# A change to a kernel

A Trainium2 kernel in Tile for eight cores. Each change is traced through the code before it is run; then its result is given, and at the end why.

## The inputs

From the reference program:

~~~python
kernel_name = 'mk_seq_postln_d1_jaxref_r8_03d467'
~~~

The reference program's inputs, by name, type and shape, before any split over the cores:

~~~text
L0_attn_x: bfloat16 [1, 2048, 128]
L0_attn_W_in: bfloat16 [784, 128]
L0_attn_dt_W: bfloat16 [16, 16]
L0_attn_dt_b: bfloat16 [16]
L0_attn_A_log: bfloat16 [16]
L0_attn_D_param: bfloat16 [16]
L0_attn_W_out: bfloat16 [128, 128]
L0_attn_norm_w: bfloat16 [128]
L0_ffn_keys: bfloat16 [16, 128]
L0_ffn_w1: bfloat16 [16, 512, 128]
L0_ffn_b1: bfloat16 [16, 512]
L0_ffn_w2: bfloat16 [16, 128, 512]
L0_ffn_b2: bfloat16 [16, 128]
L0_ffn_rw: bfloat16 [16, 128]
L0_ffn_rb: bfloat16 [16]
~~~

## The kernel

This version passes the check below.

~~~python
import math
import numpy as np
import ml_dtypes
from concourse import mybir
import concourse.bass as bass
BF = mybir.dt.bfloat16
F32 = mybir.dt.float32
ACTF = mybir.ActivationFunctionType
ALU = mybir.AluOpType
AX = mybir.AxisListType
SH = ("core_a", "core_b", "hbm")
def input_shard_spec():
    return {
        "L0_attn_x": (None, SH, None),
        "L0_ffn_w1": (SH, None, None),
        "L0_ffn_w2": (SH, None, None),
        "L0_ffn_b1": (SH, None),
    }
def _consts():
    k = np.arange(128)[:, None]
    t = np.arange(128)[None, :]
    same = (k // 64) == (t // 64)
    i64 = np.arange(64)[None, :]
    ident = (k == t).astype(np.float32)
    tst = (same & (k > t)).astype(np.float32)
    tst128 = (k > t).astype(np.float32)
    ublk = (same & (k <= t)).astype(np.float32)
    cent = ident - 1.0 / 128
    mneg = np.where(i64 < (k % 64), -30000.0, 0.0).astype(np.float32)
    tri = ((k % 64) <= i64).astype(np.float32)
    bd = ((k // 16) == (i64 // 8)).astype(np.float32)
    lo = (k[:, 0] < 64).astype(np.float32)
    on, ze = np.ones(128, np.float32), np.zeros(128, np.float32)
    ind = np.stack([lo, on, on, on, ze, ze, ze, lo, on, lo], 1)
    cb = np.concatenate([tst, tst128, ublk, cent, mneg, tri, bd, ind], 1).astype(ml_dtypes.bfloat16)
    pres = ident.copy()
    pres[:, 127] = -1.0
    pres[127, :] = 0.0
    nh = np.full((128, 2), -0.5, np.float32)
    cf = np.concatenate([ident, pres, nh], 1).astype(np.float32)
    return cb, cf
def kernel(tc, ins, outs):
    nc = tc.nc
    V, S, P, T = nc.vector, nc.scalar, nc.gpsimd, nc.tensor
    x_d, win_d, dtw_d = ins["L0_attn_x"], ins["L0_attn_W_in"], ins["L0_attn_dt_W"]
    cb_np, cf_np = _consts()
    cb_d = nc.inline_tensor(cb_np, name="cbk")
    cf_d = nc.inline_tensor(cf_np, name="cfk")
    G = [list(range(8))]
    pid = V.partition_id()
    C128 = 1.0 / math.sqrt(128.0)
    with tc.sbuf_pool(name="sb", bufs=1) as sb, tc.psum_pool(name="ps", bufs=1) as ps, \
            tc.sbuf_pool(name="sh", bufs=3) as shp, tc.manual_schedule():
        def st(shape, dt, name):
            return sb.tile(shape, dt, name=name)
        def bk(k, dt=F32):
            return ps.tile([128, 512 if dt == F32 else 1024], dt, name="b%d" % k, tag="b%d" % k)
        xb = st([128, 2, 128], BF, "xb")
        wn = st([128, 6, 128], BF, "wn")
        wl = st([16, 128], BF, "wl")
        dtw = st([16, 16], BF, "dtw")
        cb = st([128, 714], BF, "cb")
        cf = st([128, 258], F32, "cf")
        wo = st([128, 128], BF, "wo")
        dtb = st([1, 16], BF, "dtb")
        ad = st([1, 32], BF, "ad")
        nw = st([128, 1], BF, "nw")
        keys = st([16, 128], BF, "keys")
        rw = st([16, 128], BF, "rw")
        rb = st([16, 1], BF, "rb")
        b2 = st([16, 128], BF, "b2")
        w1n = st([128, 2, 512], BF, "w1n")
        w2n = st([128, 2, 512], BF, "w2n")
        b1 = st([128, 2, 4], BF, "b1")
        ident = st([128, 128], BF, "ident")
        ones = st([128, 512], BF, "ones")
        wall = st([128, 2, 8, 1024], BF, "wall")
        wmine = st([128, 2, 1024], BF, "wmine")
        rx = st([128, 9, 18], F32, "rx")
        tx = st([128, 18], F32, "tx")
        gout = st([128, 8, 256], BF, "gout")
        fin = st([128, 256], BF, "fin")
        u1 = st([128, 2, 132], F32, "u1")
        acc = st([128, 2, 132], F32, "acc")
        xpb = st([128, 2, 128], BF, "xpb")
        xpf = st([128, 2, 128], F32, "xpf")
        wTe = st([128, 256], BF, "wTe")
        wTo = st([128, 256], BF, "wTo")
        nc.sync.dma_start(out=xb[:], in_=x_d[0].rearrange("(t p) d -> p t d", p=128))
        S.dma_start(out=dtw[:], in_=dtw_d[:, :])
        nc.sync.dma_start(out=wn[:, 0:4], in_=win_d[0:512].rearrange("(t p) d -> p t d", p=128))
        S.dma_start(out=wl[:], in_=win_d[768:784])
        S.dma_start(out=dtb[:], in_=ins["L0_attn_dt_b"][:].unsqueeze(0))
        V.memset(ones[:], 1.0)
        P.memset(ident[:], 0.0)
        P.affine_select(out=ident[:], in_=ident[:], compare_op=ALU.not_equal, fill=1.0, base=0, pattern=[[-1, 128]], channel_multiplier=1)
        P.dma_start(out=ad[:, 0:16], in_=ins["L0_attn_A_log"][:].unsqueeze(0))
        P.dma_start(out=ad[:, 16:32], in_=ins["L0_attn_D_param"][:].unsqueeze(0))
        nc.sync.dma_start(out=cb[:], in_=cb_d[:, :])
        nc.sync.dma_start(out=wn[:, 4:6], in_=win_d[512:768].rearrange("(t p) d -> p t d", p=128))
        nc.sync.dma_start(out=w1n[:], in_=ins["L0_ffn_w1"].rearrange("e (p t) d -> p e (t d)", p=128))
        nc.sync.dma_start(out=w2n[:], in_=ins["L0_ffn_w2"].rearrange("e d f -> d e f"))
        nc.sync.dma_start(out=b1[:], in_=ins["L0_ffn_b1"].rearrange("e (p t) -> p e t", p=128))
        nc.sync.dma_start(out=wo[:], in_=ins["L0_attn_W_out"][:, :])
        nc.sync.dma_start(out=nw[:], in_=ins["L0_attn_norm_w"][:].unsqueeze(1))
        nc.sync.dma_start(out=cf[:], in_=cf_d[:, :])
        nc.sync.dma_start(out=keys[:], in_=ins["L0_ffn_keys"][:, :])
        nc.sync.dma_start(out=rw[:], in_=ins["L0_ffn_rw"][:, :])
        nc.sync.dma_start(out=rb[:], in_=ins["L0_ffn_rb"][:].unsqueeze(1))
        nc.sync.dma_start(out=b2[:], in_=ins["L0_ffn_b2"][:, :])
        S.preload_act_table_set("natural_log_exp_and_others")
        tst, tst128, ublk, cent = (cb[:, 128 * j:128 * (j + 1)] for j in range(4))
        mneg, tri, bdm = (cb[:, 512 + 64 * j:512 + 64 * (j + 1)] for j in range(3))
        ind = [cb[:, 704 + 5 * t:709 + 5 * t] for t in range(2)]
        identf, pres = cf[:, 0:128], cf[:, 128:256]
        nhalf = cf[:, 256:258]
        V.memset(wTe[:], 0.0)
        V.memset(wTo[:], 0.0)
        V.memset(rx[:, 0, :], 0.0)
        V.memset(u1[:, :, 128:129], math.sqrt(128e-5))
        V.memset(acc[:, :, 128:129], math.sqrt(128e-5))
        V.memset(xpb[:, :, 127:128], 1.0)
        V.memset(xpf[:, :, 127:128], 1.0)
        def busy(t_, n, w=128):
            for _ in range(n):
                T.matmul(t_[:, 0:w], ones[:, 0:128], ones[:, 0:w], start=True, stop=True)
        scr = bk(1)
        busy(scr, 4, 512)
        xt = bk(0, BF)
        for t in range(2):
            T.transpose(xt[:, 128 * t:128 * (t + 1)], xb[:, t, :], ident[:])
        xT = st([128, 256], BF, "xT")
        V.tensor_copy(xT[:], xt[:, 0:256])
        xt2 = bk(2, BF)
        T.transpose(xt2[:16, 0:16], dtw[:], ident[:16, :16])
        dtwT = st([16, 16], BF, "dtwT")
        V.tensor_copy(dtwT[:], xt2[:16, 0:16])
        busy(scr, 2)
        dp = bk(3)
        T.matmul(dp[:, 0:16], wl[:], dtwT[:], start=True, stop=True)
        wdt = st([128, 16], BF, "wdt")
        V.tensor_copy(wdt[:], dp[:, 0:16])
        dp = bk(7)
        dtp = dp[:, 0:32]
        bc = bk(4)
        for t in range(2):
            T.matmul(dtp[:, 16 * t:16 * t + 16], ones[0:1, 0:128], dtb[:], start=True, stop=False)
            T.matmul(dtp[:, 16 * t:16 * t + 16], xT[:, 128 * t:128 * t + 128], wdt[:], start=False, stop=True)
        na = st([128, 32], F32, "na")
        S.activation(na[:], dtp, ACTF.Abs)
        ee = st([128, 32], F32, "ee")
        S.activation(ee[:], na[:], ACTF.Exp, scale=-1.0)
        ll = st([128, 32], F32, "ll")
        S.activation(ll[:], ee[:], ACTF.Ln, bias=1.0)
        w0p = bk(5, BF)
        for j in range(4):
            T.transpose(w0p[:, 128 * j:128 * (j + 1)], wn[:, j, :], ident[:])
        T.matmul(bc[:, 0:32], ones[0:1, 0:128], ad[:], start=True, stop=True)
        wT = st([128, 512], BF, "wT")
        posA = st([128, 16], F32, "posA")
        S.activation(posA[:], bc[:, 0:16], ACTF.Exp)
        V.tensor_copy(wT[:], w0p[:, 0:512])
        dt = st([128, 32], F32, "dt")
        V.scalar_tensor_tensor(dt[:], dtp, 0.0, ll[:], ALU.max, ALU.add)
        dA = st([128, 2, 16], BF, "dA")
        V.scalar_tensor_tensor(dA[:], dt[:].rearrange("p (t h) -> p t h", t=2), -1.0,
                               posA[:].unsqueeze(1).to_broadcast([128, 2, 16]), ALU.mult, ALU.mult)
        dAf = dA[:].rearrange("p t h -> p (t h)")
        Db = st([128, 16], F32, "Db")
        S.copy(Db[:], bc[:, 16:32])
        nat = [bk(1), bk(2)]
        for t in range(2):
            T.matmul(nat[t][:], xT[:, 128 * t:128 * t + 128], wT[:], start=True, stop=True)
        bnat = st([128, 2, 256], BF, "bnat")
        S.copy(bnat[:, 0], nat[0][:, 256:512])
        o1 = bk(4)
        T.matmul(o1[:, 0:16], tst128, dA[:, 0], start=True, stop=False)
        T.matmul(o1[:, 0:16], ones[:, 0:128], dA[:, 1], start=False, stop=True)
        T.matmul(o1[:, 16:48], tst128, dAf, start=True, stop=True)
        T.matmul(o1[:, 48:80], tst, dAf, start=True, stop=True)
        dAr = st([128, 2, 16, 16], BF, "dAr")
        for t in range(2):
            P.tensor_copy(dAr[:, t], dA[:, t, :].unsqueeze(2).to_broadcast([128, 16, 16]))
        def rep(t, g):
            return dAr[:, t, 8 * g:8 * g + 8, :].rearrange("p h n -> p (h n)")
        w1p = bk(6, BF)
        for j in range(2):
            T.transpose(w1p[:, 128 * j:128 * (j + 1)], wn[:, 4 + j, :], ident[:])
        cwv = w1p[:, 0:256].rearrange("p (h n) -> p h n", n=16)
        wev = wTe[:].rearrange("p (h n) -> p h n", n=16)
        wov = wTo[:].rearrange("p (h n) -> p h n", n=16)
        dp2 = bk(7)
        for g in range(2):
            for t in range(2):
                T.matmul(dp2[:, 5 * g:5 * g + 5], rep(t, g), ind[t], start=(t == 0), stop=(t == 1))
        clp = bk(3)
        for g in range(2):
            for t in range(2):
                T.matmul(clp[:, 256 * g + 128 * t:256 * g + 128 * t + 128], rep(t, g), ublk, start=True, stop=True)
        de = st([128, 5, 16], F32, "de")
        S.activation(de[:].rearrange("p v h -> p (v h)"), o1[:, 0:80], ACTF.Exp)
        S.copy(bnat[:, 1], nat[1][:, 256:512])
        dec = st([128, 2, 5], F32, "dec")
        dpv = dp2[:, 0:10].rearrange("p (g c) -> p g c", g=2)
        S.activation(tx[:, 0:2], dpv[:, :, 3], ACTF.Exp)
        S.activation(dec[:], dpv, ACTF.Exp)
        R = st([128, 2, 4, 4, 64], BF, "R")
        def mkR(eng, t, a):
            hd = dA[:, t, :].rearrange("p (g a r) -> p a g r", g=2, a=4)[:, a]
            eng.tensor_tensor(R[:, t, a].rearrange("p (g r) i -> p g r i", g=2), tri.unsqueeze(1).unsqueeze(1).to_broadcast([128, 2, 2, 64]),
                              hd.unsqueeze(3).to_broadcast([128, 2, 2, 64]), ALU.mult)
        mkR(V, 0, 0)
        for a in range(3):
            mkR(P, 1, a)
        sc = st([128, 5, 16], F32, "sc")
        dtv = dt[:].rearrange("p (t h) -> p t h", t=2)
        V.tensor_tensor(sc[:, 0:1], de[:, 0:1], dtv[:, 0:1], ALU.mult)
        V.tensor_tensor(sc[:, 1:5].rearrange("p (s t) h -> p s t h", s=2), de[:, 1:5].rearrange("p (s t) h -> p s t h", s=2),
                        dtv.unsqueeze(1).to_broadcast([128, 2, 2, 16]), ALU.mult)
        wx = [st([128, 128], BF, f"wx{j}") for j in range(5)]
        def mkwx(eng, out, src, scal):
            eng.tensor_tensor(out.rearrange("p (h q) -> p h q", h=16), src.rearrange("p (h q) -> p h q", h=16),
                              scal.unsqueeze(2).to_broadcast([128, 16, 8]), ALU.mult)
        mkwx(V, wx[0][:], nat[0][:, 0:128], sc[:, 0])
        mkwx(V, wx[2][:], nat[1][:, 0:128], sc[:, 2])
        el = st([128, 2, 256], BF, "el")
        S.activation(el[:].rearrange("p g t -> p (g t)"), clp[:], ACTF.Exp)
        sp = bk(0)
        for g in range(2):
            for i, (t, v) in enumerate([(0, 0), (1, 2)]):
                T.matmul(sp[:, 64 * g:64 * g + 64], bnat[:, t, 128 * g:128 * g + 128], wx[v][:, 64 * g:64 * g + 64], start=(i == 0), stop=(i == 1))
        V.tensor_copy(wev[:, 0::2], cwv[:, 0::2])
        V.tensor_copy(wov[:, 1::2], cwv[:, 1::2])
        tm = st([128, 2, 64], F32, "tm")
        V.tensor_tensor(tm[:], sp[:, 0:128].rearrange("p (g c) -> p g c", g=2), bdm.unsqueeze(1).to_broadcast([128, 2, 64]), ALU.mult)
        V.tensor_reduce(tx[:, 2:18].rearrange("p (g q) -> p g q", g=2), tm[:].rearrange("p g (h q) -> p g q h", h=8), axis=AX.X, op=ALU.add)
        cctx = tc.collective(replica_groups=G, shared_outs=[wall[:], rx[:], gout[:]], sems=4)
        cc = cctx.__enter__()
        n1 = cc.remote_dma_broadcast_einops(rx[:, 1:9, :], tx[:], remote_sem=cc.sems[1], repeat="R p f -> S p R f")
        cc.wait_inc(cc.sems[1], n1, acquire=[rx[:]])
        bp = bk(4)
        for g in range(2):
            T.matmul(bp[:, 256 * g:256 * g + 256], wT[:, 256 + 128 * g:256 + 128 * g + 128], xT[:], start=True, stop=True)
        bt = st([128, 2, 256], BF, "bt")
        S.copy(bt[:].rearrange("p g t -> p (g t)"), bp[:])
        cm = st([128, 2, 2, 256], BF, "cm")
        cq = [bk(6), bk(7)]
        for q, w_ in enumerate([wTe, wTo]):
            for g in range(2):
                T.matmul(cq[q][:, 256 * g:256 * g + 256], w_[:, 128 * g:128 * g + 128], xT[:], start=True, stop=True)
            S.copy(cm[:, q].rearrange("p g t -> p (g t)"), cq[q][:])
        xz = st([128, 2, 256], BF, "xz")
        mkR(V, 0, 1)
        mkwx(V, wx[1][:], nat[0][:, 0:128], sc[:, 1])
        mkwx(V, wx[3][:], nat[0][:, 0:128], sc[:, 3])
        mkwx(V, wx[4][:], nat[1][:, 0:128], sc[:, 4])
        for t in range(2):
            S.copy(xz[:, t], nat[t][:, 0:256])
        mkR(V, 0, 2)
        mkR(V, 0, 3)
        mkR(P, 1, 3)
        wx0 = st([128, 2, 128], BF, "wx0")
        for t in range(2):
            mkwx(P, wx0[:, t], xz[:, t, 0:128], dtv[:, t])
        wTD = st([128, 128], BF, "wTD")
        mkwx(P, wTD[:], wT[:, 0:128], Db[:])
        lp = bk(5)
        for g in range(2):
            gs = slice(64 * g, 64 * g + 64)
            T.matmul(lp[:, 128 + 64 * g:192 + 64 * g], bnat[:, 0, 128 * g:128 * g + 128], wx[1][:, gs], start=True, stop=True)
        for g in range(2):
            gs = slice(64 * g, 64 * g + 64)
            T.matmul(lp[:, 64 * g:64 + 64 * g], bnat[0:64, 0, 128 * g:128 * g + 128], wx[3][0:64, gs], start=True, stop=True)
            T.matmul(lp[:, 256 + 64 * g:320 + 64 * g], bnat[0:64, 1, 128 * g:128 * g + 128], wx[4][0:64, gs], start=True, stop=True)
        clo = st([128, 2, 256], BF, "clo")
        cco = st([128, 2, 256], BF, "cco")
        hb = st([128, 4, 2, 64], BF, "hb")
        Sx, Ls, cbs = [], [], []
        def decay(a, k):
            d = bk(k)
            T.matmul(d[:], ident[:], mneg.unsqueeze(1).to_broadcast([128, 8, 64]), start=True, stop=False)
            for t in range(2):
                T.matmul(d[:, 256 * t:256 * t + 256], tst, R[:, t, a].rearrange("p h i -> p (h i)"), start=False, stop=(t == 1))
            L = st([128, 512], BF, f"L{a}")
            S.activation(L[:], d[:], ACTF.Exp)
            Ls.append(L)
        def scores(a, k):
            d = bk(k)
            for t in range(2):
                for c in range(2):
                    for g in range(2):
                        tok = 128 * t + 64 * c
                        T.matmul(d[64 * c:64 * c + 64, 256 * t + 128 * g:256 * t + 128 * g + 128],
                                 bt[32 * a:32 * a + 32, g, tok:tok + 64], cm[32 * a:32 * a + 32, :, g, tok:tok + 64],
                                 start=True, stop=True)
            cbs.append(d)
        def smul(a):
            s_ = st([128, 512], BF, f"S{a}")
            V.tensor_tensor(s_[:], cbs[a][:], Ls[a][:], ALU.mult)
            Sx.append(s_)
        cfull = bk(0)
        for g in range(2):
            for q, w_ in enumerate([wTe, wTo]):
                T.matmul(cfull[:, 256 * g:256 * g + 256], w_[:, 128 * g:128 * g + 128], xT[:], start=(q == 0), stop=(q == 1))
        decay(0, 3)
        V.tensor_tensor(hb[:, 0:3].rearrange("p c g q -> p (c g) q"), lp[:, 0:384].rearrange("p (k q) -> p k q", q=64),
                        bdm.unsqueeze(1).to_broadcast([128, 6, 64]), ALU.mult)
        V.tensor_tensor(clo[:].rearrange("p g t -> p (g t)"), cfull[:], el[:].rearrange("p g t -> p (g t)"), ALU.mult)
        P.tensor_copy(cco[:, :, 0:64], clo[:, :, 0:64])
        for g in range(2):
            P.tensor_tensor(cco[:, g, 64:256].rearrange("p (c i) -> p c i", c=3), clo[:, g, 64:256].rearrange("p (c i) -> p c i", c=3),
                            dec[:, g, 0:3].unsqueeze(2).to_broadcast([128, 3, 64]), ALU.mult)
        decay(1, 1)
        scores(0, 4)
        decay(2, 6)
        scores(1, 2)
        smul(0)
        for g in range(2):
            V.scalar_tensor_tensor(hb[:, 3, g], hb[:, 1, g], dec[:, g, 4:5], hb[:, 2, g], ALU.mult, ALU.add)
        decay(3, 3)
        scores(2, 7)
        smul(1)
        scores(3, 4)
        smul(2)
        smul(3)
        yp = bk(5)
        sk = dict(skip_group_check=True)
        for t in range(2):
            T.matmul(yp[:, 128 * t:128 * t + 128], xT[:, 128 * t:128 * t + 128], wTD[:], start=(t == 0), stop=False, **sk)
        for c in range(1, 4):
            t, q = divmod(c, 2)
            for g in range(2):
                T.matmul(yp[64 * q:64 * q + 64, 128 * t + 64 * g:128 * t + 64 * g + 64], clo[:, g, 64 * c:64 * c + 64], hb[:, [0, 1, 3][c - 1], g, :],
                         start=False, stop=False, **sk)
        for a in range(4):
            for t in range(2):
                for q in range(2):
                    for g in range(2):
                        for r in range(2):
                            h = 8 * g + 2 * a + r
                            off = 256 * t + 128 * g + 64 * r
                            T.matmul(yp[64 * q:64 * q + 64, 128 * t + 8 * h:128 * t + 8 * h + 8],
                                     Sx[a][64 * q:64 * q + 64, off:off + 64], wx0[64 * q:64 * q + 64, t, 8 * h:8 * h + 8],
                                     start=False, stop=False, **sk)
        sa = st([128, 2, 8, 9], F32, "sa")
        sT = st([128, 16, 9], F32, "sT")
        sH = st([128, 16, 9], F32, "sH")
        P.tensor_copy(sa[:], rx[:, :, 0:2].rearrange("p r g -> p g r").unsqueeze(2).to_broadcast([128, 2, 8, 9]))
        P.tensor_copy(sT[:], rx[:, :, 2:18].rearrange("p q c -> p c q"))
        V.tensor_tensor_scan(sH[:].rearrange("p c q -> p (c q)"), sa[:].rearrange("p g c q -> p (g c q)"), sT[:].rearrange("p c q -> p (c q)"), 0.0, ALU.mult, ALU.add)
        hin = st([128, 2, 64], BF, "hin")
        hsel = st([128, 16], F32, "hsel")
        V.tensor_copy(hsel[:].unsqueeze(2), sH[:, :, bass.ds(pid, 1)])
        V.tensor_tensor(hin[:].rearrange("p g (h q) -> p g h q", h=8), bdm.rearrange("p (h q) -> p h q", h=8).unsqueeze(1).to_broadcast([128, 2, 8, 8]),
                        hsel[:].rearrange("p (g q) -> p g q", g=2).unsqueeze(2).to_broadcast([128, 2, 8, 8]), ALU.mult)
        for t in range(2):
            for g in range(2):
                T.matmul(yp[:, 128 * t + 64 * g:128 * t + 64 * g + 64], cco[:, g, 128 * t:128 * t + 128], hin[:, g, :], start=False, stop=(t == 1 and g == 1), **sk)
        S.preload_act_table_set("gelu_and_others")
        th = st([128, 2, 128], F32, "th")
        S.activation(th[:], xz[:, :, 128:256], ACTF.Tanh, scale=0.5)
        nwf = st([128, 1], F32, "nwf")
        V.tensor_scalar(nwf[:], nw[:], 0.5, None, ALU.mult)
        sz = st([128, 2, 128], F32, "sz")
        V.scalar_tensor_tensor(sz[:], th[:], 1.0, xz[:, :, 128:256], ALU.add, ALU.mult)
        wop, xcp = bk(1), bk(2)
        T.matmul(wop[:, 0:128], wo[:], cent, start=True, stop=True)
        for t in range(2):
            T.matmul(xcp[:, 128 * t:128 * t + 128], xT[:, 128 * t:128 * t + 128], cent, start=True, stop=True)
        woT = st([128, 128], BF, "woT")
        S.activation(woT[:], wop[:, 0:128], ACTF.Copy, scale=nwf[:])
        xc = st([128, 2, 128], F32, "xc")
        S.copy(xc[:].rearrange("p t d -> p (t d)"), xcp[:, 0:256])
        y2 = st([128, 2, 128], BF, "y2")
        yT = st([128, 2, 128], BF, "yT")
        yt = bk(0, BF)
        sq = st([128, 2, 132], F32, "sq")
        ms = st([128, 2], F32, "ms")
        ms2 = st([128, 2], F32, "ms2")
        rr = st([128, 2], F32, "rr")
        ss = st([128, 2], F32, "ss")
        rs = st([128, 2], F32, "rs")
        for t in range(2):
            S.activation(sq[:, t, 0:128], yp[:, 128 * t:128 * t + 128], ACTF.Square, scale=C128, accum_out=ms[:, t:t + 1])
        for t in range(2):
            V.tensor_tensor(y2[:, t], yp[:, 128 * t:128 * t + 128], sz[:, t], ALU.mult)
        V.tensor_scalar(ms2[:], ms[:], 1e-6, None, ALU.add)
        P.tensor_tensor(rr[:], ms2[:], nhalf, ALU.pow)
        for t in range(2):
            T.transpose(yt[:, 128 * t:128 * t + 128], y2[:, t], ident[:])
        V.tensor_copy(yT[:].rearrange("p t d -> p (t d)"), yt[:, 0:256])
        ao = [bk(1), bk(2)]
        for t in range(2):
            T.matmul(ao[t][:, 0:128], yT[:, t], woT[:], start=True, stop=True)
        for t in range(2):
            V.scalar_tensor_tensor(u1[:, t, 0:128], ao[t][:, 0:128], rr[:, t:t + 1], xc[:, t], ALU.mult, ALU.add)
            S.activation(sq[:, t, 0:129], u1[:, t, 0:129], ACTF.Square, scale=C128, accum_out=ss[:, t:t + 1])
            P.tensor_tensor(rs[:, t:t + 1], ss[:, t:t + 1], nhalf[:, 0:1], ALU.pow)
        for t in range(2):
            V.tensor_scalar(xpb[:, t, 0:127], u1[:, t, 0:127], rs[:, t:t + 1], None, ALU.mult)
        for t in range(2):
            V.tensor_scalar(xpf[:, t, 0:127], u1[:, t, 0:127], rs[:, t:t + 1], None, ALU.mult)
        def prep(e, k):
            w127 = st([128, 4], BF, f"w127{e}")
            w1v = w1n[:, e].rearrange("p (t d) -> p t d", t=4)
            P.tensor_scalar(w127[:], w1v[:, :, 127], -1.0, None, ALU.mult)
            P.tensor_copy(w1v[:, :, 127], b1[:, e])
            hw = [bk(k), bk(k + 1)]
            for t in range(4):
                T.matmul(hw[0][:, 128 * t:128 * t + 128], w1v[:, t], ident[:], start=True, stop=False, **sk)
                T.matmul(hw[0][0:127, 128 * t:128 * t + 128], w127[:, t:t + 1].to_broadcast([128, 127]), ident[:], start=False, stop=True, **sk)
            for t in range(4):
                T.matmul(hw[1][:, 128 * t:128 * t + 128], w2n[:, e, t:512:4], cent, start=True, stop=True)
            S.copy(wmine[:, e, 0:512], hw[0][:])
            S.copy(wmine[:, e, 512:1024], hw[1][:])
        for e in range(2):
            prep(e, [6, 3][e])
            n = cc.remote_dma_broadcast_einops(wall[:, e], wmine[:, e], remote_sem=cc.sems[[0, 2][e]], repeat="R p f -> S p R f")
            cc.wait_inc(cc.sems[[0, 2][e]], n, acquire=[wall[:, e]])
        k2 = st([16, 128], F32, "k2")
        V.scalar_tensor_tensor(k2[:], keys[:], 2.0, rw[:], ALU.mult, ALU.add)
        ksq = st([16, 128], F32, "ksq")
        nk = st([16, 1], F32, "nk")
        S.activation(ksq[:], keys[:], ACTF.Square, accum_out=nk[:])
        k3 = st([16, 128], F32, "k3")
        V.tensor_scalar(k3[:], k2[:], k2[:, 127:128], None, ALU.subtract)
        V.tensor_tensor(k3[:, 127:128], rb[:], nk[:], ALU.subtract)
        b2m = st([16, 1], F32, "b2m")
        b2c = st([16, 128], BF, "b2c")
        V.tensor_reduce(b2m[:], b2[:], axis=AX.X, op=ALU.add)
        V.tensor_scalar(b2m[:], b2m[:], 1.0 / 128, None, ALU.mult)
        V.tensor_scalar(b2c[:], b2[:], b2m[:], None, ALU.subtract)
        o1 = bk(0)
        T.transpose(o1[:, 0:16], k3[:], identf[:16, :16])
        kT = st([128, 16], F32, "kT")
        V.tensor_copy(kT[:], o1[:, 0:16])
        xfbp = bk(5, BF)
        for t in range(2):
            T.transpose(xfbp[:, 128 * t:128 * t + 128], xpb[:, t], ident[:])
        xfb = st([128, 256], BF, "xfb")
        V.tensor_copy(xfb[:], xfbp[:, 0:256])
        order = [(s, r) for s in range(2) for r in range(8)]
        hid = {}
        def mm1(i):
            s, r = order[i]
            hs = shp.tile([128, 1024], BF, name="hs")
            for u in range(2):
                hp = bk([1, 3, 6][i % 3] + u)
                for t in range(2):
                    f = 128 * (2 * u + t)
                    T.matmul(hp[:, 256 * t:256 * t + 256], wall[:, s, r, f:f + 128], xfb[:], start=True, stop=True)
                S.activation(hs[:, 512 * u:512 * u + 512], hp[:], ACTF.Gelu)
            hid[i] = hs
        gate = st([128, 2, 16], F32, "gate")
        def mm2(i):
            s, r = order[i]
            e = 2 * r + s
            op = bk([0, 5][i % 2])
            hv = hid[i][:].rearrange("f (t p j) -> f t j p", t=4, j=2)
            for j in range(2):
                for t in range(4):
                    T.matmul(op[:, 128 * j:128 * j + 128], hv[:, t, j], wall[:, s, r, 512 + 128 * t:512 + 128 * t + 128], start=(t == 0), stop=(t == 3))
            for j in range(2):
                V.scalar_tensor_tensor(acc[:, j, 0:128], op[:, 128 * j:128 * j + 128], gate[:, j, e:e + 1], acc[:, j, 0:128], ALU.mult, ALU.add)
        mm1(0)
        xfp = bk(0)
        for t in range(2):
            T.transpose(xfp[:, 128 * t:128 * t + 128], xpf[:, t, :], identf)
        xff = st([128, 256], F32, "xff")
        V.tensor_copy(xff[:], xfp[:, 0:256])
        xsel = xff[:].rearrange("d (p j) -> d j p", j=2)
        mm1(1)
        lg_ps = bk(5)
        for j in range(2):
            T.matmul(lg_ps[:, 16 * j:16 * j + 16], xsel[:, j], kT[:], start=True, stop=True)
        lg = st([128, 2, 16], F32, "lg")
        V.tensor_copy(lg[:].rearrange("p j e -> p (j e)"), lg_ps[:, 0:32])
        m8 = st([128, 2, 8], F32, "m8")
        for j in range(2):
            V.max(m8[:, j], lg[:, j])
        hm = st([128, 2], F32, "hm")
        V.tensor_scalar(hm[:], m8[:, :, 0], -0.5, None, ALU.mult)
        tg = st([128, 2, 16], F32, "tg")
        for j in range(2):
            S.activation(tg[:, j], lg[:, j], ACTF.Tanh, scale=0.5, bias=hm[:, j:j + 1])
        mk = st([128, 2, 16], F32, "mk")
        V.tensor_tensor(mk[:], lg[:], m8[:, :, 3:4].to_broadcast([128, 2, 16]), ALU.is_ge)
        den = st([128, 2, 16], F32, "den")
        V.tensor_scalar(den[:], tg[:], -1.0, 1.0, ALU.mult, ALU.add)
        num = st([128, 2, 16], F32, "num")
        V.scalar_tensor_tensor(num[:], tg[:], 1.0, mk[:], ALU.add, ALU.mult)
        rec = st([128, 2, 16], F32, "rec")
        V.reciprocal(rec[:], den[:])
        gu = st([128, 2, 16], F32, "gu")
        V.tensor_tensor(gu[:], num[:], rec[:], ALU.mult)
        gsum = st([128, 2], F32, "gsum")
        V.tensor_reduce(gsum[:], gu[:], axis=AX.X, op=ALU.add)
        gr = st([128, 2], F32, "gr")
        V.reciprocal(gr[:], gsum[:])
        V.tensor_tensor(gate[:], gu[:], gr[:].unsqueeze(2).to_broadcast([128, 2, 16]), ALU.mult)
        mm1(2)
        gb = st([128, 2, 16], BF, "gb")
        V.tensor_copy(gb[:], gate[:])
        gtp = bk(5, BF)
        for j in range(2):
            T.transpose(gtp[:16, 128 * j:128 * j + 128], gb[:, j, :], ident[:])
        gT = st([16, 256], BF, "gT")
        V.tensor_copy(gT[:], gtp[:16, 0:256])
        r_ps = bk(0)
        for j in range(2):
            T.matmul(r_ps[:, 128 * j:128 * j + 128], xsel[:, j], pres, start=True, stop=False)
            T.matmul(r_ps[:, 128 * j:128 * j + 128], gT[:, 128 * j:128 * j + 128], b2c[:], start=False, stop=True)
        V.tensor_copy(acc[:, :, 0:128], r_ps[:, 0:256].rearrange("p (j d) -> p j d", j=2))
        mm2(0)
        for i in range(1, 16):
            if i + 2 < 16:
                mm1(i + 2)
            mm2(i)
        s2 = st([128, 2], F32, "s2")
        rs2 = st([128, 2], F32, "rs2")
        for j in range(2):
            S.activation(sq[:, j, 0:129], acc[:, j, 0:129], ACTF.Square, scale=C128, accum_out=s2[:, j:j + 1])
            P.tensor_tensor(rs2[:, j:j + 1], s2[:, j:j + 1], nhalf[:, 0:1], ALU.pow)
            V.tensor_scalar(fin[:, 128 * j:128 * j + 128], acc[:, j, 0:128], rs2[:, j:j + 1], None, ALU.mult)
        n = cc.remote_dma_broadcast_einops(gout[:], fin[:], remote_sem=cc.sems[3], repeat="R p f -> S p R f")
        cc.wait_inc(cc.sems[3], n, acquire=[gout[:]])
        cctx.__exit__(None, None, None)
        nc.sync.dma_start(out=outs[0][0].rearrange("(r p j) d -> p r (j d)", r=8, p=128), in_=gout[:])
~~~

## The check

Each version is built for the chip and then run in the instruction-level simulator with its race detector on. The run must end, and the outputs must be finite and agree with the reference within bounds. A version can fail by a data race, a semaphore race, a deadlock, NaN or inf, wrong values, a read of memory that it has not written, or a refusal by the build. The simulator fills memory that was never written with NaN and refuses most reads of bytes that still belong to an earlier tile. Tile gives a tile its slot at its first write; tiles of one tag take their slots in the order in which the code first writes them, while other ready work may be reordered; a deadlock over slots is found when the kernel is built.

## Change 1, to the kernel above

~~~diff
--- before.py
+++ after.py
@@ -87,14 +87,14 @@
         wTe = st([128, 256], BF, "wTe")
         wTo = st([128, 256], BF, "wTo")
         nc.sync.dma_start(out=xb[:], in_=x_d[0].rearrange("(t p) d -> p t d", p=128))
-        S.dma_start(out=dtw[:], in_=dtw_d[:, :])
         nc.sync.dma_start(out=wn[:, 0:4], in_=win_d[0:512].rearrange("(t p) d -> p t d", p=128))
-        S.dma_start(out=wl[:], in_=win_d[768:784])
-        S.dma_start(out=dtb[:], in_=ins["L0_attn_dt_b"][:].unsqueeze(0))
         V.memset(ones[:], 1.0)
+        P.dma_start(out=dtw[:], in_=dtw_d[:, :])
+        P.dma_start(out=wl[:], in_=win_d[768:784])
+        P.dma_start(out=dtb[:], in_=ins["L0_attn_dt_b"][:].unsqueeze(0))
+        P.dma_start(out=ad[:, 0:16], in_=ins["L0_attn_A_log"][:].unsqueeze(0))
         P.memset(ident[:], 0.0)
         P.affine_select(out=ident[:], in_=ident[:], compare_op=ALU.not_equal, fill=1.0, base=0, pattern=[[-1, 128]], channel_multiplier=1)
-        P.dma_start(out=ad[:, 0:16], in_=ins["L0_attn_A_log"][:].unsqueeze(0))
         P.dma_start(out=ad[:, 16:32], in_=ins["L0_attn_D_param"][:].unsqueeze(0))
         nc.sync.dma_start(out=cb[:], in_=cb_d[:, :])
         nc.sync.dma_start(out=wn[:, 4:6], in_=win_d[512:768].rearrange("(t p) d -> p t d", p=128))
@@ -126,20 +126,20 @@
                 T.matmul(t_[:, 0:w], ones[:, 0:128], ones[:, 0:w], start=True, stop=True)
         scr = bk(1)
         busy(scr, 4, 512)
-        xt = bk(0, BF)
-        for t in range(2):
-            T.transpose(xt[:, 128 * t:128 * (t + 1)], xb[:, t, :], ident[:])
-        xT = st([128, 256], BF, "xT")
-        V.tensor_copy(xT[:], xt[:, 0:256])
         xt2 = bk(2, BF)
         T.transpose(xt2[:16, 0:16], dtw[:], ident[:16, :16])
         dtwT = st([16, 16], BF, "dtwT")
         V.tensor_copy(dtwT[:], xt2[:16, 0:16])
-        busy(scr, 2)
+        xt = bk(0, BF)
+        for t in range(2):
+            T.transpose(xt[:, 128 * t:128 * (t + 1)], xb[:, t, :], ident[:])
+        xT = st([128, 256], BF, "xT")
+        V.tensor_copy(xT[:], xt[:, 0:256])
         dp = bk(3)
         T.matmul(dp[:, 0:16], wl[:], dtwT[:], start=True, stop=True)
         wdt = st([128, 16], BF, "wdt")
         V.tensor_copy(wdt[:], dp[:, 0:16])
+        busy(scr, 3)
         dp = bk(7)
         dtp = dp[:, 0:32]
         bc = bk(4)
@@ -168,6 +168,7 @@
         dAf = dA[:].rearrange("p t h -> p (t h)")
         Db = st([128, 16], F32, "Db")
         S.copy(Db[:], bc[:, 16:32])
+        busy(scr, 5)
         nat = [bk(1), bk(2)]
         for t in range(2):
             T.matmul(nat[t][:], xT[:, 128 * t:128 * t + 128], wT[:], start=True, stop=True)
@@ -298,6 +299,23 @@
             s_ = st([128, 512], BF, f"S{a}")
             V.tensor_tensor(s_[:], cbs[a][:], Ls[a][:], ALU.mult)
             Sx.append(s_)
+        w127 = [st([128, 4], BF, f"w127{e}") for e in range(2)]
+        w1v = [w1n[:, e].rearrange("p (t d) -> p t d", t=4) for e in range(2)]
+        sk = dict(skip_group_check=True)
+        def prep_mm(e, k):
+            hw = [bk(k), bk(k + 1)]
+            for t in range(4):
+                T.matmul(hw[0][:, 128 * t:128 * t + 128], w1v[e][:, t], ident[:], start=True, stop=False, **sk)
+                T.matmul(hw[0][0:127, 128 * t:128 * t + 128], w127[e][:, t:t + 1].to_broadcast([128, 127]), ident[:], start=False, stop=True, **sk)
+            for t in range(4):
+                T.matmul(hw[1][:, 128 * t:128 * t + 128], w2n[:, e, t:512:4], cent, start=True, stop=True)
+            return hw
+        def prep_out(e, hw):
+            S.copy(wmine[:, e, 0:512], hw[0][:])
+            S.copy(wmine[:, e, 512:1024], hw[1][:])
+        def send(e):
+            n = cc.remote_dma_broadcast_einops(wall[:, e], wmine[:, e], remote_sem=cc.sems[[0, 2][e]], repeat="R p f -> S p R f")
+            cc.wait_inc(cc.sems[[0, 2][e]], n, acquire=[wall[:, e]])
         cfull = bk(0)
         for g in range(2):
             for q, w_ in enumerate([wTe, wTo]):
@@ -306,42 +324,42 @@
         V.tensor_tensor(hb[:, 0:3].rearrange("p c g q -> p (c g) q"), lp[:, 0:384].rearrange("p (k q) -> p k q", q=64),
                         bdm.unsqueeze(1).to_broadcast([128, 6, 64]), ALU.mult)
         V.tensor_tensor(clo[:].rearrange("p g t -> p (g t)"), cfull[:], el[:].rearrange("p g t -> p (g t)"), ALU.mult)
+        for e in range(2):
+            P.tensor_scalar(w127[e][:], w1v[e][:, :, 127], -1.0, None, ALU.mult)
+            P.tensor_copy(w1v[e][:, :, 127], b1[:, e])
         P.tensor_copy(cco[:, :, 0:64], clo[:, :, 0:64])
         for g in range(2):
             P.tensor_tensor(cco[:, g, 64:256].rearrange("p (c i) -> p c i", c=3), clo[:, g, 64:256].rearrange("p (c i) -> p c i", c=3),
                             dec[:, g, 0:3].unsqueeze(2).to_broadcast([128, 3, 64]), ALU.mult)
         decay(1, 1)
         scores(0, 4)
-        decay(2, 6)
+        hw0 = prep_mm(0, 6)
+        prep_out(0, hw0)
         scores(1, 2)
         smul(0)
         for g in range(2):
             V.scalar_tensor_tensor(hb[:, 3, g], hb[:, 1, g], dec[:, g, 4:5], hb[:, 2, g], ALU.mult, ALU.add)
-        decay(3, 3)
-        scores(2, 7)
+        decay(2, 3)
+        scores(2, 4)
         smul(1)
-        scores(3, 4)
-        smul(2)
-        smul(3)
-        yp = bk(5)
-        sk = dict(skip_group_check=True)
-        for t in range(2):
-            T.matmul(yp[:, 128 * t:128 * t + 128], xT[:, 128 * t:128 * t + 128], wTD[:], start=(t == 0), stop=False, **sk)
-        for c in range(1, 4):
-            t, q = divmod(c, 2)
-            for g in range(2):
-                T.matmul(yp[64 * q:64 * q + 64, 128 * t + 64 * g:128 * t + 64 * g + 64], clo[:, g, 64 * c:64 * c + 64], hb[:, [0, 1, 3][c - 1], g, :],
-                         start=False, stop=False, **sk)
-        for a in range(4):
-            for t in range(2):
-                for q in range(2):
-                    for g in range(2):
-                        for r in range(2):
-                            h = 8 * g + 2 * a + r
-                            off = 256 * t + 128 * g + 64 * r
-                            T.matmul(yp[64 * q:64 * q + 64, 128 * t + 8 * h:128 * t + 8 * h + 8],
-                                     Sx[a][64 * q:64 * q + 64, off:off + 64], wx0[64 * q:64 * q + 64, t, 8 * h:8 * h + 8],
-                                     start=False, stop=False, **sk)
+        decay(3, 6)
+        scores(3, 7)
+        nwf = st([128, 1], F32, "nwf")
+        V.tensor_scalar(nwf[:], nw[:], 0.5, None, ALU.mult)
+        S.preload_act_table_set("gelu_and_others")
+        th = st([128, 2, 128], F32, "th")
+        S.activation(th[:], xz[:, :, 128:256], ACTF.Tanh, scale=0.5)
+        wxp = bk(0)
+        T.matmul(wxp[:, 0:128], wo[:], cent, start=True, stop=True)
+        for t in range(2):
+            T.matmul(wxp[:, 128 + 128 * t:256 + 128 * t], xT[:, 128 * t:128 * t + 128], cent, start=True, stop=True)
+        woT = st([128, 128], BF, "woT")
+        S.activation(woT[:], wxp[:, 0:128], ACTF.Copy, scale=nwf[:])
+        xc = st([128, 2, 128], F32, "xc")
+        S.copy(xc[:].rearrange("p t d -> p (t d)"), wxp[:, 128:384])
+        ksq = st([16, 128], F32, "ksq")
+        nk = st([16, 1], F32, "nk")
+        S.activation(ksq[:], keys[:], ACTF.Square, accum_out=nk[:])
         sa = st([128, 2, 8, 9], F32, "sa")
         sT = st([128, 16, 9], F32, "sT")
         sH = st([128, 16, 9], F32, "sH")
@@ -353,27 +371,48 @@
         V.tensor_copy(hsel[:].unsqueeze(2), sH[:, :, bass.ds(pid, 1)])
         V.tensor_tensor(hin[:].rearrange("p g (h q) -> p g h q", h=8), bdm.rearrange("p (h q) -> p h q", h=8).unsqueeze(1).to_broadcast([128, 2, 8, 8]),
                         hsel[:].rearrange("p (g q) -> p g q", g=2).unsqueeze(2).to_broadcast([128, 2, 8, 8]), ALU.mult)
-        for t in range(2):
-            for g in range(2):
-                T.matmul(yp[:, 128 * t + 64 * g:128 * t + 64 * g + 64], cco[:, g, 128 * t:128 * t + 128], hin[:, g, :], start=False, stop=(t == 1 and g == 1), **sk)
-        S.preload_act_table_set("gelu_and_others")
-        th = st([128, 2, 128], F32, "th")
-        S.activation(th[:], xz[:, :, 128:256], ACTF.Tanh, scale=0.5)
-        nwf = st([128, 1], F32, "nwf")
-        V.tensor_scalar(nwf[:], nw[:], 0.5, None, ALU.mult)
+        smul(2)
         sz = st([128, 2, 128], F32, "sz")
         V.scalar_tensor_tensor(sz[:], th[:], 1.0, xz[:, :, 128:256], ALU.add, ALU.mult)
-        wop, xcp = bk(1), bk(2)
-        T.matmul(wop[:, 0:128], wo[:], cent, start=True, stop=True)
-        for t in range(2):
-            T.matmul(xcp[:, 128 * t:128 * t + 128], xT[:, 128 * t:128 * t + 128], cent, start=True, stop=True)
-        woT = st([128, 128], BF, "woT")
-        S.activation(woT[:], wop[:, 0:128], ACTF.Copy, scale=nwf[:])
-        xc = st([128, 2, 128], F32, "xc")
-        S.copy(xc[:].rearrange("p t d -> p (t d)"), xcp[:, 0:256])
+        smul(3)
+        yp = bk(5)
+        for t in range(2):
+            T.matmul(yp[:, 128 * t:128 * t + 128], xT[:, 128 * t:128 * t + 128], wTD[:], start=(t == 0), stop=False, **sk)
+        for c in range(1, 4):
+            t, q = divmod(c, 2)
+            for g in range(2):
+                T.matmul(yp[64 * q:64 * q + 64, 128 * t + 64 * g:128 * t + 64 * g + 64], clo[:, g, 64 * c:64 * c + 64], hb[:, [0, 1, 3][c - 1], g, :],
+                         start=False, stop=False, **sk)
+        def intra(a):
+            for t in range(2):
+                for q in range(2):
+                    for g in range(2):
+                        for r in range(2):
+                            h = 8 * g + 2 * a + r
+                            off = 256 * t + 128 * g + 64 * r
+                            T.matmul(yp[64 * q:64 * q + 64, 128 * t + 8 * h:128 * t + 8 * h + 8],
+                                     Sx[a][64 * q:64 * q + 64, off:off + 64], wx0[64 * q:64 * q + 64, t, 8 * h:8 * h + 8],
+                                     start=False, stop=(a == 3 and t == 1 and q == 1 and g == 1 and r == 1), **sk)
+        intra(0)
+        intra(1)
+        for t in range(2):
+            for g in range(2):
+                T.matmul(yp[:, 128 * t + 64 * g:128 * t + 64 * g + 64], cco[:, g, 128 * t:128 * t + 128], hin[:, g, :], start=False, stop=False, **sk)
+        intra(2)
+        hw1 = prep_mm(1, 1)
+        prep_out(1, hw1)
+        intra(3)
+        send(0)
+        send(1)
+        k2 = st([16, 128], F32, "k2")
+        P.tensor_scalar(k2[:], keys[:], 2.0, None, ALU.mult)
+        P.tensor_tensor(k2[:], k2[:], rw[:], ALU.add)
+        k3 = st([16, 128], F32, "k3")
+        P.tensor_scalar(k3[:], k2[:], k2[:, 127:128], None, ALU.subtract)
+        P.tensor_tensor(k3[:, 127:128], rb[:], nk[:], ALU.subtract)
         y2 = st([128, 2, 128], BF, "y2")
         yT = st([128, 2, 128], BF, "yT")
-        yt = bk(0, BF)
+        yt = [bk(0, BF), bk(3, BF)]
         sq = st([128, 2, 132], F32, "sq")
         ms = st([128, 2], F32, "ms")
         ms2 = st([128, 2], F32, "ms2")
@@ -381,64 +420,41 @@
         ss = st([128, 2], F32, "ss")
         rs = st([128, 2], F32, "rs")
         for t in range(2):
+            V.tensor_tensor(y2[:, t], yp[:, 128 * t:128 * t + 128], sz[:, t], ALU.mult)
+        for t in range(2):
             S.activation(sq[:, t, 0:128], yp[:, 128 * t:128 * t + 128], ACTF.Square, scale=C128, accum_out=ms[:, t:t + 1])
         for t in range(2):
-            V.tensor_tensor(y2[:, t], yp[:, 128 * t:128 * t + 128], sz[:, t], ALU.mult)
+            T.transpose(yt[t][:, 0:128], y2[:, t], ident[:])
+            V.tensor_copy(yT[:, t], yt[t][:, 0:128])
         V.tensor_scalar(ms2[:], ms[:], 1e-6, None, ALU.add)
         P.tensor_tensor(rr[:], ms2[:], nhalf, ALU.pow)
-        for t in range(2):
-            T.transpose(yt[:, 128 * t:128 * t + 128], y2[:, t], ident[:])
-        V.tensor_copy(yT[:].rearrange("p t d -> p (t d)"), yt[:, 0:256])
-        ao = [bk(1), bk(2)]
+        o1 = bk(4)
+        T.transpose(o1[:, 0:16], k3[:], identf[:16, :16])
+        kT = st([128, 16], F32, "kT")
+        V.tensor_copy(kT[:], o1[:, 0:16])
+        ao = [bk(6), bk(7)]
         for t in range(2):
             T.matmul(ao[t][:, 0:128], yT[:, t], woT[:], start=True, stop=True)
         for t in range(2):
             V.scalar_tensor_tensor(u1[:, t, 0:128], ao[t][:, 0:128], rr[:, t:t + 1], xc[:, t], ALU.mult, ALU.add)
             S.activation(sq[:, t, 0:129], u1[:, t, 0:129], ACTF.Square, scale=C128, accum_out=ss[:, t:t + 1])
-            P.tensor_tensor(rs[:, t:t + 1], ss[:, t:t + 1], nhalf[:, 0:1], ALU.pow)
+        P.tensor_tensor(rs[:], ss[:], nhalf, ALU.pow)
+        xfbp = [bk(5, BF), bk(0, BF)]
+        xfb = st([128, 256], BF, "xfb")
         for t in range(2):
             V.tensor_scalar(xpb[:, t, 0:127], u1[:, t, 0:127], rs[:, t:t + 1], None, ALU.mult)
+        busy(bk(4), 24)
+        for t in range(2):
+            T.transpose(xfbp[t][:, 0:128], xpb[:, t], ident[:])
+        V.tensor_copy(xfb[:, 0:128], xfbp[0][:, 0:128])
+        S.copy(xfb[:, 128:256], xfbp[1][:, 0:128])
         for t in range(2):
             V.tensor_scalar(xpf[:, t, 0:127], u1[:, t, 0:127], rs[:, t:t + 1], None, ALU.mult)
-        def prep(e, k):
-            w127 = st([128, 4], BF, f"w127{e}")
-            w1v = w1n[:, e].rearrange("p (t d) -> p t d", t=4)
-            P.tensor_scalar(w127[:], w1v[:, :, 127], -1.0, None, ALU.mult)
-            P.tensor_copy(w1v[:, :, 127], b1[:, e])
-            hw = [bk(k), bk(k + 1)]
-            for t in range(4):
-                T.matmul(hw[0][:, 128 * t:128 * t + 128], w1v[:, t], ident[:], start=True, stop=False, **sk)
-                T.matmul(hw[0][0:127, 128 * t:128 * t + 128], w127[:, t:t + 1].to_broadcast([128, 127]), ident[:], start=False, stop=True, **sk)
-            for t in range(4):
-                T.matmul(hw[1][:, 128 * t:128 * t + 128], w2n[:, e, t:512:4], cent, start=True, stop=True)
-            S.copy(wmine[:, e, 0:512], hw[0][:])
-            S.copy(wmine[:, e, 512:1024], hw[1][:])
-        for e in range(2):
-            prep(e, [6, 3][e])
-            n = cc.remote_dma_broadcast_einops(wall[:, e], wmine[:, e], remote_sem=cc.sems[[0, 2][e]], repeat="R p f -> S p R f")
-            cc.wait_inc(cc.sems[[0, 2][e]], n, acquire=[wall[:, e]])
-        k2 = st([16, 128], F32, "k2")
-        V.scalar_tensor_tensor(k2[:], keys[:], 2.0, rw[:], ALU.mult, ALU.add)
-        ksq = st([16, 128], F32, "ksq")
-        nk = st([16, 1], F32, "nk")
-        S.activation(ksq[:], keys[:], ACTF.Square, accum_out=nk[:])
-        k3 = st([16, 128], F32, "k3")
-        V.tensor_scalar(k3[:], k2[:], k2[:, 127:128], None, ALU.subtract)
-        V.tensor_tensor(k3[:, 127:128], rb[:], nk[:], ALU.subtract)
         b2m = st([16, 1], F32, "b2m")
         b2c = st([16, 128], BF, "b2c")
         V.tensor_reduce(b2m[:], b2[:], axis=AX.X, op=ALU.add)
         V.tensor_scalar(b2m[:], b2m[:], 1.0 / 128, None, ALU.mult)
         V.tensor_scalar(b2c[:], b2[:], b2m[:], None, ALU.subtract)
-        o1 = bk(0)
-        T.transpose(o1[:, 0:16], k3[:], identf[:16, :16])
-        kT = st([128, 16], F32, "kT")
-        V.tensor_copy(kT[:], o1[:, 0:16])
-        xfbp = bk(5, BF)
-        for t in range(2):
-            T.transpose(xfbp[:, 128 * t:128 * t + 128], xpb[:, t], ident[:])
-        xfb = st([128, 256], BF, "xfb")
-        V.tensor_copy(xfb[:], xfbp[:, 0:256])
         order = [(s, r) for s in range(2) for r in range(8)]
         hid = {}
         def mm1(i):
@@ -452,15 +468,15 @@
                 S.activation(hs[:, 512 * u:512 * u + 512], hp[:], ACTF.Gelu)
             hid[i] = hs
         gate = st([128, 2, 16], F32, "gate")
-        def mm2(i):
+        def mm2(i, js=(0, 1), k=None):
             s, r = order[i]
             e = 2 * r + s
-            op = bk([0, 5][i % 2])
+            op = bk([0, 5][i % 2] if k is None else k)
             hv = hid[i][:].rearrange("f (t p j) -> f t j p", t=4, j=2)
-            for j in range(2):
+            for j in js:
                 for t in range(4):
                     T.matmul(op[:, 128 * j:128 * j + 128], hv[:, t, j], wall[:, s, r, 512 + 128 * t:512 + 128 * t + 128], start=(t == 0), stop=(t == 3))
-            for j in range(2):
+            for j in js:
                 V.scalar_tensor_tensor(acc[:, j, 0:128], op[:, 128 * j:128 * j + 128], gate[:, j, e:e + 1], acc[:, j, 0:128], ALU.mult, ALU.add)
         mm1(0)
         xfp = bk(0)
@@ -512,13 +528,15 @@
             T.matmul(r_ps[:, 128 * j:128 * j + 128], gT[:, 128 * j:128 * j + 128], b2c[:], start=False, stop=True)
         V.tensor_copy(acc[:, :, 0:128], r_ps[:, 0:256].rearrange("p (j d) -> p j d", j=2))
         mm2(0)
-        for i in range(1, 16):
+        for i in range(1, 14):
             if i + 2 < 16:
                 mm1(i + 2)
             mm2(i)
         s2 = st([128, 2], F32, "s2")
         rs2 = st([128, 2], F32, "rs2")
         for j in range(2):
+            mm2(14, (j,), [0, 1][j])
+            mm2(15, (j,), [5, 3][j])
             S.activation(sq[:, j, 0:129], acc[:, j, 0:129], ACTF.Square, scale=C128, accum_out=s2[:, j:j + 1])
             P.tensor_tensor(rs2[:, j:j + 1], s2[:, j:j + 1], nhalf[:, 0:1], ALU.pow)
             V.tensor_scalar(fin[:, 128 * j:128 * j + 128], acc[:, j, 0:128], rs2[:, j:j + 1], None, ALU.mult)
~~~

### Trace

1. Hunks in order.
 - Loads of `dtw`, `wl`, `dtb` move from the S queue to the P queue, and the first `ad` half is issued earlier.
 - The `dtw` transpose (bank 2) goes before the `xb` transposes (bank 0). `busy(scr, 3)` replaces 2 and `busy(scr, 5)` is added, on bank 1.
 - `prep` splits into `prep_mm`, `prep_out` and `send`, and `sk` is defined earlier.
 - `decay`/`scores` change banks: decay 0..3 on 3,1,3,6; scores 0..3 on 4,2,4,7. `prep_mm(0, 6)` takes 6 and 7.
 - `nwf`, `th`, `woT`, `xc`, `nk` move up; `wxp` (bank 0) replaces `wop`/`xcp`.
 - `yp` starts after `smul(3)`; `intra` is split around the `hin` matmuls and `prep_mm(1, 1)` (banks 1, 2); the sends follow.
 - `k2`/`k3` go to P. `yt` uses banks 0 and 3, `o1` bank 4, `ao` 6 and 7, `xfbp` 5 and 0, and `busy(bk(4), 24)` is added.
 - `mm2` gains `js` and `k`; experts 14 and 15 are done per `j` on banks 0,5 then 1,3.

2. Startup. `dtw`, `wl`, `dtb`, `ad` each still have one writer per byte before their readers, and Tile tracks a DMA's completion whichever engine issues it. They are plain copies, which SWDGE can do. `ident` is written by P later than before; all its readers come after it in the code. `dtwT` and `xT` are written before `dp` and `dtp` use them.

3. Does `busy(scr, 5)` touch a bank that already belongs to `nat`? `scr` is first written at `busy(scr, 4, 512)`, its last access is the new call, and `nat = [bk(1), bk(2)]` is on the next line. Bank 2's `xt2` was read by the `dtwT` copy. The order holds.

4. One-slot PSUM tags: a tile written before the preceding tile's last reader in program order could block for ever. Middle part, by bank:
 - b0: `sp` is read by `tm`; `cfull` is read by `clo`; `wxp` is read by `woT` and `xc`; then `yt[0]`, read by the `yT` copy; then `xfbp[1]`, read by `S.copy`; then `xfp`.
 - b1: `nat[0]`, last read by the `xz` copy; decay 1, read by its Exp; `hw1[0]`, read by `prep_out(1, hw1)`; then `hp`.
 - b2: `nat[1]`; scores 1, read by `smul(1)`, which precedes `prep_mm(1, 1)`; `hw1[1]`.
 - b3: `clp`; decay 0; decay 2; `yt[1]`; then `hp` of `mm1(1)`.
 - b4: `bp`; scores 0, read by `smul(0)`, which stands before `scores(2, 4)`; scores 2, read by `smul(2)`; `o1`, read by `kT`; the busy tile; `hp`.
 - b5: `lp`, read by `hb`; `yp`, read by `y2` and Square; `xfbp[0]`.
 - b6/b7: `cq`; `hw0`, read by `prep_out(0, hw0)`; decay 3 and scores 3, the latter read by `smul(3)`; `ao`; `hp` of `mm1(2)`.
 Every last reader precedes the next first write, so no cycle forms.

5. List indices. `Ls` is appended by decay 0,1,2,3, `cbs` by scores 0,1,2,3, and `Sx` by `smul` 0,1,2,3. At `smul(2)`, `cbs[2]` is the bank 4 tile and `Ls[2]` comes from `decay(2, 3)`. `intra(3)` finds `Sx[3]`.

6. Does reordering the `yp` accumulation lose a partial sum? The first matmul, `start=(t == 0)`, covers 128 partitions, so all four quadrants of bank 5 have their bits cleared. The Trainium skill's PSUM page says that a matmul without `first_mm` then overwrites where the bit is clear and adds where it is set; that gives the `t=1` half its first value. All later ones have `start=False`, so their order is free. `prep_mm(1, 1)`, in the middle, starts groups in banks 1 and 2 only. The `stop` flag now sits on `intra(3)`'s last matmul; the same page gives `last_mm` no observable effect, and `**sk` skips the group check.

7. `prep_mm`: for each `t` the pair of matmuls finishes before the next `start=True` clears the bank's bits, so completed columns keep their data. `wxp` has three single-matmul groups at columns 0, 128 and 256; `xc` reads 128:384, which matches.

8. `w127[e]` is computed from column 127 before `P.tensor_copy(w1v[e][:, :, 127], b1[:, e])` overwrites it, for both `e`, and before the PE reads. Each Pool core stays on its own partitions there.

9. Activation tables. After `S.preload_act_table_set("gelu_and_others")` S runs Tanh, Copy, Square and Gelu. The last Exp is in `decay(3, 6)`, above it. No Exp meets the wrong set.

10. New Pool work. `k2 = keys*2 + rw` in two instructions gives the same value in fp32. `k3` subtracts a `[16,1]` fp32 scalar, then column 127 takes `rb - nk`; `nk` is written by the earlier Square. All operands are in SBUF, so the PSUM ban on GpSimd is respected. `rs` now takes `ss` whole, [128,2] against `nhalf` [128,2], after both Squares.

11. Can the sends hang? On each core `send(0)` then `send(1)` use semaphores `sems[0]` and `sems[2]`, one use each; `sems[1]` and `sems[3]` are unchanged. Even if a wait blocked the issuing engine, every core broadcasts 0 before waiting for 0, and broadcast 0 needs only `wmine[:, 0]`. Before that, V waits for `rx` in the scan, while `tx` went out long before. `wmine` is written by both `prep_out` calls first, and `wall` is read only in `mm1`, after the acquire. Which engine holds the wait is in unprinted code; neither case closes a cycle.

12. `xfb`: V writes columns 0:128 and S writes 128:256, from different banks, and `mm1` reads the whole. `xpf` is written before `xfp`'s transposes. `yp` is read by V and S in one bank; Tile serializes a same-bank pair of two engines within a tensor.

13. Tail. The loop i=1..13 calls `mm1(3)`..`mm1(15)`. `hs` slots: `mm1(3)` reuses the slot of 0, last read by `mm2(0)`; `mm1(15)` reuses that of 12, read by `mm2(12)` one trip before. After the loop 14 and 15 are live in two slots and nothing is allocated.
 j=0: bank 0 after `mm2(12)`, bank 5 after `mm2(13)`. j=1: bank 1 after `hp` of `mm1(15)` (15%3=0, banks 1 and 2), bank 3 after `mm1(13)` (banks 3 and 4). Those Gelus have read them.
 Each `op` is read only at the columns `128*j` just written, so no unwritten column is met. `acc[:, j]` gets both terms before its Square.

14. Names: `nwf`, `th`, `woT`, `xc`, `k2`, `k3`, `kT` are each defined once now, before use. `busy(bk(4), 24)` writes a tile that nobody reads, as `scr` does. SBUF tiles do not grow.

15. Nothing followed leads to a failure. The riskiest new access is the reuse of bank 4 by `scores(2, 4)`, closed by `smul(0)` standing above it, with `intra` reordered around `hin` next. The forecast is a pass; the remaining doubt is about builder checks on the Pool forms and the moved `stop`.

Verdict before the run: it passes the check (chance of passing: 85 in 100).

### Result

The version passed the check.

## Why change 1 passed

A near version was refused by the build:

~~~text
ValueError: I-556: Engine Pool is invalid for TensorScalarPtr instruction. Must be DVE. A scalar_tensor_tensor runs only on the Vector engine (DVE), and the compiler refuses the program. Use nc.vector.scalar_tensor_tensor
~~~

From that version to this one:

~~~diff
--- before.py
+++ after.py
@@ -406,5 +406,6 @@
         send(1)
         k2 = st([16, 128], F32, "k2")
-        P.scalar_tensor_tensor(k2[:], keys[:], 2.0, rw[:], ALU.mult, ALU.add)
+        P.tensor_scalar(k2[:], keys[:], 2.0, None, ALU.mult)
+        P.tensor_tensor(k2[:], k2[:], rw[:], ALU.add)
         k3 = st([16, 128], F32, "k3")
         P.tensor_scalar(k3[:], k2[:], k2[:, 127:128], None, ALU.subtract)
~~~

The weak place is `k2`, which the change moves to Pool. It is now built from `P.tensor_scalar(k2[:], keys[:], 2.0, None, ALU.mult)` and `P.tensor_tensor(k2[:], k2[:], rw[:], ALU.add)`.

The near version had `P.scalar_tensor_tensor(k2[:], keys[:], 2.0, rw[:], ALU.mult, ALU.add)` there, and the build refused it: "Engine Pool is invalid for TensorScalarPtr instruction. Must be DVE." The deciding rule comes from the message. In the kernel before the change the same fused form stood on `V`, which is the engine the message asks for.

The two replacements are different instructions, and this build accepted both on Pool. Doubling a bf16 key is exact in fp32, and the add gives `keys*2 + rw` as before. All operands are SBUF tiles on partitions 0 to 15, so one Q7 core does both instructions and Tile orders the read of `k2`.

Bank reuse is the other risk. Bank 4 passes from `scores(0, 4)` to `scores(2, 4)`, with `smul(0)` above the second. Banks 6 and 7 pass from `hw0` to `decay(3, 6)` and `scores(3, 7)`, with `prep_out(0, hw0)` above both.

On a chip. No chip run of this version is shown, and a pass in the simulator leaves that open.

The trace in hindsight. Step 4's bank list settled the bank reuse, and step 10's Pool check stood at the deciding place. Step 10 checked memories and values but not which instructions Pool may run; step 15 left "builder checks on the Pool forms" open, and the build settles that.

Step 1 is false in "experts 14 and 15": these are positions in `order`, (1, 6) and (1, 7), so `e = 2 * r + s` gives 13 and 15.

Step 11 is false in "V waits for `rx` in the scan": `rx` is read by the Pool copies into `sa` and `sT`, and the scan reads those. Its branch on which engine holds the wait was left open; `cc.wait_inc` by default only declares the count, and this core's later reads and writes of the acquired buffer wait for it.

Step 11 is also false in "`wall` is read only in `mm1`": `mm2` reads its columns from 512 on, also after the acquire, so the conclusion stands.

To carry over. When an elementwise step moves from the Vector engine to Pool, check that Pool may run that very instruction as well as that its operands are in SBUF; `scalar_tensor_tensor` is refused there, while the `tensor_scalar` and `tensor_tensor` used here build.
